# A change to a kernel

A Trainium2 kernel in Tile. Each change is traced through the code before it is run; then its result is given, and at the end why.

## The inputs

The reference program's inputs, by name, type and shape:

~~~text
x: float32 [128, 128, 256]
adj: int32 [128, 128, 128]
L0_gnn_W: float32 [256, 256]
L0_gnn_a_src: float32 [4, 64]
L0_gnn_a_dst: float32 [4, 64]
L1_gnn_weight: float32 [3, 256, 256]
L1_gnn_w_ih: float32 [768, 256]
L1_gnn_w_hh: float32 [768, 256]
L1_gnn_b_ih: float32 [768]
L1_gnn_b_hh: float32 [768]
L2_gnn_adj: float32 [1]
L2_gnn_weight: float32 [4, 256, 256]
L2_gnn_bias: float32 [256]
L3_gnn_W: float32 [256, 256]
L3_gnn_a: float32 [1, 512]
~~~

## The kernel

This version passes the check below.

~~~python
from contextlib import ExitStack
import concourse.bass as bass
import concourse.tile as tile
from concourse import mybir
from concourse.bass import ts
from concourse.masks import make_identity
from concourse._compat import with_exitstack
F32 = mybir.dt.float32
BF16 = mybir.dt.bfloat16
I32 = mybir.dt.int32
AF = mybir.ActivationFunctionType
ALU = mybir.AluOpType
AX = mybir.AxisListType
P = 128
N = 128
D = 256
C = D // P
H, F = 4, 64
L = 3
R = 4
G = 4
EPS = 1e-5
SLOPE = 0.2
NEG = -1e30
@with_exitstack
def kernel_body(ctx: ExitStack, tc: tile.TileContext, a: dict, out: bass.AP):
    nc = tc.nc
    x, adj = a["x"], a["adj"]
    B = x.shape[0]
    NG = B // G
    cp = ctx.enter_context(tc.tile_pool(name="const", bufs=1))
    sp = ctx.enter_context(tc.tile_pool(name="work", bufs=1))
    pp = ctx.enter_context(tc.tile_pool(name="psum", bufs=4, space=bass.MemoryType.PSUM))
    def bank(*shape, tag="ps"):
        t = pp.tile([P, 512], F32, tag=tag, name=tag)
        n = 1
        for s in shape:
            n *= s
        if len(shape) == 1:
            return t[:, :n]
        names = "abcd"[: len(shape)]
        sizes = {k: s for k, s in zip(names[1:], shape[1:])}
        return t[:, :n].rearrange(f"p ({' '.join(names)}) -> p {' '.join(names)}", **sizes)
    def matmul(ps, lhsT, rhs, start=True, stop=True):
        nc.tensor.matmul(ps, lhsT, rhs, start=start, stop=stop)
    def transpose(ps, src):
        nc.tensor.transpose(ps, src, ident)
    ident = cp.tile([P, P], F32, tag="ident", name="ident")
    make_identity(nc, ident)
    neghalf = cp.tile([P, G], F32, tag="neghalf", name="neghalf")
    nc.gpsimd.memset(neghalf, -0.5)
    negone = cp.tile([P, 1], F32, tag="negone", name="negone")
    nc.gpsimd.memset(negone, -1.0)
    unmet = cp.tile([P, NG], F32, tag="unmet", name="unmet")
    def load_inputs(g, graphs=None):
        graphs = slice(g * G, (g + 1) * G) if graphs is None else graphs
        xt = sp.tile([P, G, D], F32, tag="x0", name=f"x0_{g}", bufs=2)
        at = sp.tile([P, G, N], I32, tag="adj", name=f"adj_{g}", bufs=4)
        nc.sync.dma_start(xt, x[graphs].rearrange("g n d -> n g d"))
        nc.sync.dma_start(at, adj[graphs].rearrange("g n m -> n g m"))
        return xt, at
    w0 = cp.tile([P, C, D + 2 * H], F32, tag="w0", name="w0")
    nc.sync.dma_start(w0[:, :, :D], a["L0_gnn_W"].rearrange("(c p) o -> p c o", p=P))
    vec = sp.tile([P, 4, D], F32, tag="elu", name="vec", bufs=2)
    nc.sync.dma_start(vec[:, 0, :], a["L0_gnn_a_src"].rearrange("h f -> (h f)").partition_broadcast(P))
    nc.sync.dma_start(vec[:, 1, :], a["L0_gnn_a_dst"].rearrange("h f -> (h f)").partition_broadcast(P))
    nc.sync.dma_start(vec[:, 2, :], a["L3_gnn_a"][0, :D].partition_broadcast(P))
    nc.sync.dma_start(vec[:, 3, :], a["L3_gnn_a"][0, D:].partition_broadcast(P))
    queued = {0: load_inputs(0)}
    w1 = []
    for l, tag in enumerate(("hr", "xb", "x3T")):
        w1.append(sp.tile([P, C, D], F32, tag=tag, name=f"w1_{l}"))
        nc.scalar.dma_start(w1[l], a["L1_gnn_weight"][l].rearrange("(c p) o -> p c o", p=P))
    wih = []
    for e, tag in enumerate(("wh3", "x3")):
        wih.append(sp.tile([P, 3 * D], F32, tag=tag, name=f"wih_{e}"))
        nc.scalar.dma_start(wih[e], a["L1_gnn_w_ih"][e * P : (e + 1) * P, :])
    whh = cp.tile([P, C, 3 * D], F32, tag="whh", name="whh")
    nc.scalar.dma_start(whh, a["L1_gnn_w_hh"].rearrange("(c p) o -> p c o", p=P))
    bih = cp.tile([P, 3 * C], F32, tag="bih", name="bih")
    nc.scalar.dma_start(bih, a["L1_gnn_b_ih"])
    bhh = cp.tile([P, 3 * C], F32, tag="bhh", name="bhh")
    nc.scalar.dma_start(bhh, a["L1_gnn_b_hh"])
    w2 = cp.tile([P, R, C, D], F32, tag="w2", name="w2")
    nc.scalar.dma_start(w2, a["L2_gnn_weight"].rearrange("r (c p) o -> p r c o", p=P))
    b2 = cp.tile([P, D], F32, tag="b2", name="b2")
    nc.scalar.dma_start(b2, a["L2_gnn_bias"].partition_broadcast(P))
    w3 = cp.tile([P, C, D + 2], F32, tag="w3", name="w3")
    nc.scalar.dma_start(w3[:, :, :D], a["L3_gnn_W"].rearrange("(c p) o -> p c o", p=P))
    for c in range(C):
        for i in range(4):
            w, nh = (w0, H) if i < 2 else (w3, 1)
            prod = sp.tile([P, D], F32, tag="n", name=f"prod_{c}_{i}", bufs=2)
            nc.vector.tensor_mul(prod, w[:, c, :D], vec[:, i, :])
            lo = D + i % 2 * nh
            nc.vector.tensor_reduce(w[:, c, lo : lo + nh], prod.rearrange("p (h f) -> p h f", h=nh), AX.X, ALU.add)
    identb = cp.tile([P, P], BF16, tag="identb", name="identb")
    nc.vector.tensor_copy(identb, ident)
    picks = {}
    for S in (G * H, G):
        one = sp.tile([3 * S, S], F32, tag="pick", name=f"one_{S}", bufs=2)
        nc.vector.tensor_add(one, ident[: 3 * S, :S], ident[: 3 * S, S : 2 * S])
        nc.vector.tensor_add(one, one, ident[: 3 * S, 2 * S : 3 * S])
        picks[S] = cp.tile([3 * S, S, P], BF16, tag=f"pick{S}", name=f"pick_{S}")
        nc.vector.tensor_copy(picks[S], one.unsqueeze(2).to_broadcast([3 * S, S, P]))
    bhalf = cp.tile([P, 2 * C], F32, tag="bhalf", name="bhalf")
    nc.vector.tensor_add(bhalf, bih[:, : 2 * C], bhh[:, : 2 * C])
    nc.vector.tensor_scalar(bhalf, bhalf, 0.5, None, ALU.mult)
    bhn = cp.tile([P, C], F32, tag="bhn", name="bhn")
    nc.vector.tensor_scalar(bhn, bhh[:, 2 * C :], 0.5, None, ALU.mult)
    wc = cp.tile([P, L, C, 3 * D], F32, tag="wc", name="wc")
    def fold_weights():
        for l in range(L):
            w1T = sp.tile([P, C, D], F32, tag="agT", name=f"w1T_{l}", bufs=4)
            for e in range(C):
                ps = bank(C, P)
                for c in range(C):
                    transpose(ps[:, c, :], w1[l][:, c, ts(e, P)])
                nc.scalar.copy(w1T[:, e, :].rearrange("p (c d) -> p c d", c=C), ps)
            for c in range(C):
                for lo, hi in ((0, 512), (512, 3 * D)):
                    ps = bank(hi - lo)
                    for e in range(C):
                        matmul(ps, w1T[:, e, ts(c, P)], wih[e][:, lo:hi], start=e == 0, stop=e == C - 1)
                    nc.vector.tensor_copy(wc[:, l, c, lo:hi], ps)
    def transposed(src, tag, name, bufs=1):
        t = sp.tile([P, C, G * N], F32, tag=tag, name=name, bufs=bufs)
        for c in range(C):
            ps = bank(G, N)
            for g in range(G):
                transpose(ps[:, g, :], src[:, g, ts(c, P)])
            nc.scalar.copy(t[:, c, :].rearrange("p (g n) -> p g n", g=G), ps)
        return t
    def layernorm(y, tag, name, bufs=1):
        st = sp.tile([P, G, 6], F32, tag="st", name=f"st_{name}", bufs=2)
        mv = sp.tile([P, G, 2], F32, tag="mv", name=f"mv_{name}", bufs=2)
        rs = sp.tile([P, G], F32, tag="rs", name=f"rs_{name}", bufs=2)
        mr = sp.tile([P, G], F32, tag="mr", name=f"mr_{name}", bufs=2)
        o = sp.tile([P, G, D], F32, tag=tag, name=name, bufs=bufs)
        for g in range(G):
            nc.vector.bn_stats(st[:, g, :], y[:, g, :])
        for g in range(G):
            nc.vector.bn_aggr(mv[:, g, :], st[:, g, :])
        nc.vector.tensor_scalar(rs, mv[:, :, 1], EPS, None, ALU.add)
        nc.gpsimd.tensor_tensor(rs, rs, neghalf, ALU.pow)
        nc.vector.scalar_tensor_tensor(mr, mv[:, :, 0], -1.0, rs, ALU.mult, ALU.mult)
        for g in range(G):
            nc.scalar.activation(
                o[:, g, :], y[:, g, :], AF.Identity, bias=mr[:, g : g + 1], scale=rs[:, g : g + 1]
            )
        return o
    def residual_elu(h, xin, name):
        t = sp.tile([P, G, D], F32, tag="elu", name=f"elu_{name}", bufs=2)
        for k in range(0, G, 2):
            s = slice(k, k + 2)
            nc.vector.tensor_scalar(t[:, s], h[:, s], 0.0, None, ALU.min)
            nc.scalar.activation(t[:, s], t[:, s], AF.Exp)
            nc.vector.scalar_tensor_tensor(t[:, s], h[:, s], 0.0, t[:, s], ALU.max, ALU.add)
            nc.vector.scalar_tensor_tensor(h[:, s], t[:, s], -1.0, xin[:, s], ALU.add, ALU.add)
        return h
    def softmax_unscaled(em, nm, den, cols):
        nc.vector.scalar_tensor_tensor(em, em, SLOPE, em, ALU.mult, ALU.max)
        nc.vector.tensor_reduce(nm[:, cols], em, AX.X, ALU.max, negate=True)
        for r, i in enumerate(range(cols.start, cols.stop)):
            nc.scalar.activation(
                em[:, r, :], em[:, r, :], AF.Exp, bias=nm[:, i : i + 1], accum_out=den[:, i : i + 1]
            )
    def split(cols, name):
        g, h = cols.shape[1], cols.shape[2]
        t = sp.tile([P, 3, g, h], BF16, tag="split", name=f"split_{name}", bufs=2)
        r = sp.tile([P, g, h], F32, tag="rest", name=f"rest_{name}", bufs=2)
        nc.vector.tensor_copy(t[:, 0], cols)
        nc.vector.tensor_sub(r, cols, t[:, 0])
        nc.vector.tensor_copy(t[:, 1], r)
        nc.vector.tensor_sub(t[:, 2], r, t[:, 1])
        return t.rearrange("p k g h -> p (k g h)")
    def as_rows(cols, name):
        k = cols.shape[1]
        ps = pp.tile([P, 1024], BF16, tag="ps", name="psb")[:k, :N]
        nc.tensor.transpose(ps, cols, identb)
        rows = sp.tile([k, N], BF16, tag="rows", name=f"rows_{name}", bufs=2)
        nc.scalar.copy(rows, ps)
        return rows
    def absent(adj_t, name):
        nbias = sp.tile([P, G, N], F32, tag="nbias", name=f"nbias_{name}", bufs=2)
        nc.vector.tensor_scalar(nbias, adj_t, 0.0, NEG, ALU.is_le, ALU.mult)
        return nbias
    def head(st, inputs):
        g0 = st["g"]
        x0, adj_t = inputs()
        st["adj"] = adj_t
        if st["relations"] < R:
            above = sp.tile([P, G, N], F32, tag="adj_f", name=f"above_{g0}")
            nc.scalar.activation(above, adj_t, AF.Relu, bias=negone, accum_out=unmet[:, g0 : g0 + 1])
        nbias = absent(adj_t, f"0_{g0}")
        xT = transposed(x0, "x0T", f"x0T_{g0}")
        wh = sp.tile([P, G, D + 2 * H], F32, tag="wh0", name=f"wh0_{g0}")
        for g in range(G):
            ps = bank(D + 2 * H)
            for c in range(C):
                matmul(ps, xT[:, c, ts(g, N)], w0[:, c, :], start=c == 0, stop=c == C - 1)
            nc.scalar.copy(wh[:, g, :], ps)
        parts = split(wh[:, :, D + H :], f"0_{g0}")
        yield
        rows = as_rows(parts, f"0_{g0}")
        em = sp.tile([P, G, H, N], F32, tag="em", name=f"em0_{g0}")
        nm = sp.tile([P, G * H], F32, tag="nm", name=f"nm0_{g0}", bufs=2)
        den = sp.tile([P, G * H], F32, tag="den", name=f"den0_{g0}", bufs=2)
        for g in range(G):
            ps = bank(H, N)
            for h in range(H):
                matmul(ps[:, h, :], picks[G * H][:, g * H + h, :], rows)
            for h in range(H):
                nc.vector.scalar_tensor_tensor(
                    em[:, g, h, :], ps[:, h, :], wh[:, g, D + h : D + h + 1], nbias[:, g, :], ALU.add, ALU.add
                )
            softmax_unscaled(em[:, g], nm, den, slice(g * H, (g + 1) * H))
        yield
        y = sp.tile([P, G, D], F32, tag="y", name=f"y0_{g0}", bufs=3)
        for k in range(0, G, 2):
            aTs = []
            for g in range(k, k + 2):
                ps = bank(H, N)
                for h in range(H):
                    transpose(ps[:, h, :], em[:, g, h, :])
                aT = sp.tile([P, H, N], F32, tag="aT", name=f"aT0_{g0}_{g}", bufs=3)
                nc.vector.tensor_copy(aT, ps)
                aTs.append(aT)
            cols = slice(k * H, (k + 2) * H)
            nc.vector.reciprocal(den[:, cols], den[:, cols])
            ps = bank(2, H, F)
            for i, aT in enumerate(aTs):
                for h in range(H):
                    matmul(ps[:, i, h, :], aT[:, h, :], wh[:, k + i, ts(h, F)])
            nc.vector.tensor_tensor(
                y[:, k : k + 2, :].rearrange("p g (h f) -> p (g h) f", h=H),
                ps.rearrange("p g h f -> p (g h) f"),
                den[:, cols].unsqueeze(2).to_broadcast([P, 2 * H, F]),
                ALU.mult,
            )
            if k + 2 < G:
                yield
        residual_elu(y, x0, f"0_{g0}")
        st["x1"] = layernorm(y, "x1", f"x1_{g0}", bufs=2)
        edge = sp.tile([P, G, N], F32, tag="edge", name=f"edge_{g0}", bufs=2)
        nc.vector.tensor_scalar(edge, adj_t, 0.0, None, ALU.not_equal)
        st["edge"] = edge
        yield
    def neighbours(src, edge, c, name):
        agT = sp.tile([P, G * N], F32, tag="agT", name=name, bufs=4)
        ps = bank(G, N)
        for g in range(G):
            matmul(ps[:, g, :], src[:, g, :], edge[:, g, :])
        nc.vector.tensor_copy(agT, ps.rearrange("p g n -> p (g n)"))
        return agT
    def body(st):
        g0, x1, edge = st["g"], st["x1"], st["edge"]
        hT = transposed(x1, "hT", f"h0T_{g0}", bufs=3)
        agT = [neighbours(x1[:, :, ts(c, P)], edge, c, f"agT0{c}_{g0}") for c in range(C)]
        for l in range(L):
            last = l == L - 1
            hn = sp.tile([P, C, G * N], F32, tag="hT", name=f"h{l + 1}T_{g0}", bufs=3)
            ag_next = []
            def turn(c, hn=hn, ag_next=ag_next, l=l):
                ps = bank(G, N)
                for g in range(G):
                    transpose(ps[:, g, :], hn[:, c, ts(g, N)])
                hN = sp.tile([P, G, N], F32, tag="hN", name=f"h{l + 1}N{c}_{g0}", bufs=3)
                nc.scalar.copy(hN, ps)
                ag_next.append(neighbours(hN, edge, c, f"agT{l + 1}{c}_{g0}"))
            for c in range(C):
                parts = (
                    (0, (whh, wc[:, l])),
                    (1, (whh, wc[:, l])),
                    (2, (whh,)),
                    (2, (wc[:, l],)),
                )
                gates = [bank(G * N, tag="gate") for _ in parts]
                halves = ((0,), (1,)) if c == 0 else ((0, 1),)
                for ks in halves:
                    for ps, (sel, ws) in zip(gates, parts):
                        for k in ks:
                            for w in ws:
                                s = hT[:, k, :] if w is whh else agT[k]
                                matmul(
                                    ps, w[:, k, ts(sel * C + c, P)], s,
                                    start=k == 0 and w is ws[0], stop=k == C - 1 and w is ws[-1],
                                )
                    if len(ks) == 1 and ks[0] == 0 and l > 0:
                        yield
                        turn_last(1)
                rz = sp.tile([P, 2, G * N], F32, tag="rz", name=f"rz{l}{c}_{g0}", bufs=2)
                for sel in range(2):
                    b = bhalf[:, sel * C + c : sel * C + c + 1]
                    nc.scalar.activation(rz[:, sel, :], gates[sel], AF.Tanh, bias=b, scale=0.5)
                n = sp.tile([P, G * N], F32, tag="n", name=f"n{l}{c}_{g0}", bufs=2)
                nc.scalar.activation(n, gates[2], AF.Identity, bias=bhn[:, c : c + 1], scale=0.5)
                nc.vector.scalar_tensor_tensor(n, rz[:, 0, :], 1.0, n, ALU.add, ALU.mult)
                nc.vector.tensor_add(n, n, gates[3])
                nc.scalar.activation(n, n, AF.Tanh, bias=bih[:, 2 * C + c : 2 * C + c + 1])
                d = sp.tile([P, G * N], F32, tag="d", name=f"d{l}{c}_{g0}", bufs=2)
                nc.gpsimd.tensor_sub(d, hT[:, c, :], n)
                nc.vector.scalar_tensor_tensor(d, rz[:, 1, :], 1.0, d, ALU.add, ALU.mult)
                nc.vector.scalar_tensor_tensor(hn[:, c, :], d, 0.5, n, ALU.mult, ALU.add)
                if c == 0:
                    yield
            if not last:
                turn(0)
            turn_last = turn
            hT, agT = hn, ag_next
        st["h"] = hT
        yield
    def tail(st):
        g0, x1, hT, adj_t, relations = st["g"], st["x1"], st["h"], st["adj"], st["relations"]
        y = sp.tile([P, G, D], F32, tag="y", name=f"y1_{g0}", bufs=3)
        for c in range(C):
            ps = bank(G, N)
            for g in range(G):
                transpose(ps[:, g, :], hT[:, c, ts(g, N)])
            nc.vector.tensor_add(y[:, :, ts(c, P)], ps, x1[:, :, ts(c, P)])
        adj_f = sp.tile([P, G, N], F32, tag="adj_f", name=f"adj_f_{g0}")
        nc.gpsimd.tensor_copy(adj_f, adj_t)
        x2 = layernorm(y, "x2", f"x2_{g0}")
        xb = sp.tile([P, G, D], F32, tag="xb", name=f"xb_{g0}")
        for g in range(G):
            nc.gpsimd.tensor_add(xb[:, g, :], x2[:, g, :], b2)
        yield
        rel = sp.tile([P, G, relations, N], F32, tag="em3" if relations == 1 else "em", name=f"rel_{g0}", bufs=2 if relations == 1 else 1)
        ps = bank(G, N)
        for g in range(G):
            transpose(ps[:, g, :], adj_f[:, g, :])
        for r in range(relations):
            nc.vector.tensor_scalar(rel[:, :, r, :], ps, float(r + 1), None, ALU.is_equal)
        y = sp.tile([P, G, D], F32, tag="y", name=f"y2_{g0}", bufs=3)
        step = G // relations
        for k in range(0, G, step):
            hr = sp.tile([P, C, step, relations, N], F32, tag="hr", name=f"hr_{g0}_{k}")
            for c in range(C):
                ps = bank(step, relations, N)
                for g in range(k, k + step):
                    matmul(ps[:, g - k], x2[:, g, ts(c, P)], rel[:, g, :relations, :])
                nc.scalar.copy(hr[:, c], ps)
            if k + step == G:
                yield
            for pair in range(k, k + step, 2):
                graphs = range(pair, min(pair + 2, k + step))
                ps = bank(len(graphs), D)
                for i in graphs:
                    for r in range(relations):
                        for c in range(C):
                            matmul(
                                ps[:, i - pair, :],
                                hr[:, c, i - k, r, :],
                                w2[:, r, c, :],
                                start=r == 0 and c == 0,
                                stop=r == relations - 1 and c == C - 1,
                            )
                s = slice(graphs.start, graphs.stop)
                nc.vector.tensor_add(y[:, s, :], ps, xb[:, s, :])
        x3 = layernorm(y, "x3", f"x3_{g0}")
        nbias = absent(adj_t, f"3_{g0}")
        yield
        xT = transposed(x3, "x3T", f"x3T_{g0}")
        wh = sp.tile([P, G, D + 2], F32, tag="wh3", name=f"wh3_{g0}")
        for g in range(G):
            ps = bank(D + 2)
            for c in range(C):
                matmul(ps, xT[:, c, ts(g, N)], w3[:, c, :], start=c == 0, stop=c == C - 1)
            nc.scalar.copy(wh[:, g, :], ps)
        parts = split(wh[:, :, D + 1 :], f"3_{g0}")
        yield
        rows = as_rows(parts, f"3_{g0}")
        em = sp.tile([P, G, N], F32, tag="em3", name=f"em3_{g0}", bufs=2)
        nm = sp.tile([P, G], F32, tag="nm", name=f"nm3_{g0}", bufs=2)
        den = sp.tile([P, G], F32, tag="den", name=f"den3_{g0}", bufs=2)
        ps = bank(G, N)
        for g in range(G):
            matmul(ps[:, g, :], picks[G][:, g, :], rows)
        for g in range(G):
            nc.vector.scalar_tensor_tensor(
                em[:, g, :], ps[:, g, :], wh[:, g, D : D + 1], nbias[:, g, :], ALU.add, ALU.add
            )
        softmax_unscaled(em, nm, den, slice(0, G))
        nc.vector.reciprocal(den, den)
        yield
        aT = sp.tile([P, G, N], F32, tag="aT", name=f"aT3_{g0}", bufs=3)
        ps = bank(G, N)
        for g in range(G):
            transpose(ps[:, g, :], em[:, g, :])
        nc.scalar.copy(aT, ps)
        yield
        y = sp.tile([P, G, D], F32, tag="y", name=f"y3_{g0}", bufs=3)
        for k in range(0, G, 2):
            ps = bank(2, D)
            for g in range(k, k + 2):
                matmul(ps[:, g - k, :], aT[:, g, :], wh[:, g, :D])
            nc.vector.tensor_tensor(
                y[:, k : k + 2, :], ps, den[:, k : k + 2].unsqueeze(2).to_broadcast([P, 2, D]), ALU.mult
            )
        residual_elu(y, x3, f"3_{g0}")
        o = layernorm(y, "o", f"o_{g0}", bufs=2)
        st["store"](o)
        yield
    PERIOD = "bethbehbetbhthbbt"
    def start(g0):
        st = {"g": g0, "relations": 1}
        def inputs():
            got = queued.pop(g0)
            if g0 + 1 < NG:
                queued[g0 + 1] = load_inputs(g0 + 1)
            return got
        def store(o):
            nc.sync.dma_start(out[g0 * G : (g0 + 1) * G].rearrange("g n d -> n g d"), o)
        st["store"] = store
        return st, head(st, inputs)
    def step(gen):
        if gen is not None:
            next(gen, None)
    st, h = start(0)
    step(h)
    step(h)
    fold_weights()
    for _ in h:
        pass
    states = {0: st}
    t = e = None
    for p in range(NG + 2):
        b = body(states[p]) if p < NG else None
        e, t = t, tail(states.pop(p - 1)) if 0 < p <= NG else None
        h = None
        if p + 1 < NG:
            states[p + 1], h = start(p + 1)
        for which in PERIOD:
            step({"b": b, "h": h, "t": t, "e": e}[which])
    total = sp.tile([P, 1], F32, tag="total", name="total")
    nc.vector.tensor_reduce(total, unmet, AX.X, ALU.add)
    ones = sp.tile([P, 1], F32, tag="ones", name="ones")
    nc.vector.memset(ones, 1.0)
    ps = bank(1)
    matmul(ps[:1, :], total, ones)
    again = sp.tile([1, 1], I32, tag="again", name="again")
    nc.vector.tensor_scalar(again, ps[:1, :], 0.0, None, ALU.is_gt)
    redo = nc.values_load(again[:1, :1], min_val=0, max_val=1)
    with tc.If(redo > 0):
        with tc.For_i(0, B, G) as first:
            def inputs():
                return load_inputs("all", bass.ds(first, G))
            def store(o):
                nc.sync.dma_start(out[bass.ds(first, G)].rearrange("g n d -> n g d"), o)
            st = {"g": "all", "relations": R, "store": store}
            for stage in (lambda: head(st, inputs), lambda: body(st), lambda: tail(st)):
                for _ in stage():
                    pass
_INS = [
    "x", "adj", "L0_gnn_W", "L0_gnn_a_src", "L0_gnn_a_dst", "L1_gnn_weight", "L1_gnn_w_ih", "L1_gnn_w_hh",
    "L1_gnn_b_ih", "L1_gnn_b_hh", "L2_gnn_weight", "L2_gnn_bias", "L3_gnn_W", "L3_gnn_a",
]
_OUT = ((128, 128, 256), "float32")
def kernel(**inputs):
    import numpy as _np
    import concourse.bacc as _bacc
    import concourse.tile as _tile
    from concourse import mybir as _mybir
    from concourse.bass_utils import run_bass_kernel_spmd as _run
    laid = {name: _np.asarray(inputs[name]) for name in _INS}
    for name in ("L1_gnn_w_ih", "L1_gnn_w_hh", "L3_gnn_W"):
        laid[name] = laid[name].T
    for name in ("L1_gnn_b_ih", "L1_gnn_b_hh"):
        laid[name] = laid[name].reshape(-1, P).T
    nc = _bacc.Bacc("TRN2", target_bir_lowering=False, num_devices=1)
    arrays, args = {}, {}
    for name in _INS:
        v = _np.ascontiguousarray(laid[name])
        arrays[f"in_{name}_dram"] = v
        args[name] = nc.dram_tensor(
            f"in_{name}_dram", v.shape, _mybir.dt.from_np(v.dtype), kind="ExternalInput"
        ).ap()
    shape, dtype = _OUT
    out = nc.dram_tensor("out_0_dram", shape, _mybir.dt.from_np(_np.dtype(dtype)), kind="ExternalOutput").ap()
    with _tile.TileContext(nc) as tc:
        kernel_body(tc, args, out)
    r = _run(nc, [arrays], core_ids=[0])
    return r.results[0]["out_0_dram"]
~~~

## The check

Each version is built for the chip and then run in the instruction-level simulator with its race detector on. The run must end, and the outputs must be finite and agree with the reference within bounds. A version can fail by a data race, a semaphore race, a deadlock, NaN or inf, wrong values, a read of memory that it has not written, or a refusal by the build. The simulator fills memory that was never written with NaN and refuses most reads of bytes that still belong to an earlier tile. Tile gives a tile its slot at its first write; tiles of one tag take their slots in the order in which the code first writes them, while other ready work may be reordered; a deadlock over slots is found when the kernel is built.

## Change 1, to the kernel above

~~~diff
--- before.py
+++ after.py
@@ -18,6 +18,7 @@
 H, F = 4, 64
 L = 3
 R = 4
+Q = 32
 G = 4
 EPS = 1e-5
 SLOPE = 0.2
@@ -30,6 +31,7 @@
     NG = B // G
     cp = ctx.enter_context(tc.tile_pool(name="const", bufs=1))
     sp = ctx.enter_context(tc.tile_pool(name="work", bufs=1))
+    dp = ctx.enter_context(tc.tile_pool(name="scratch", bufs=2, space=bass.MemoryType.DRAM))
     pp = ctx.enter_context(tc.tile_pool(name="psum", bufs=4, space=bass.MemoryType.PSUM))
     def bank(*shape, tag="ps"):
         t = pp.tile([P, 512], F32, tag=tag, name=tag)
@@ -52,21 +54,44 @@
     negone = cp.tile([P, 1], F32, tag="negone", name="negone")
     nc.gpsimd.memset(negone, -1.0)
     unmet = cp.tile([P, NG], F32, tag="unmet", name="unmet")
-    def load_inputs(g, graphs=None):
-        graphs = slice(g * G, (g + 1) * G) if graphs is None else graphs
-        xt = sp.tile([P, G, D], F32, tag="x0", name=f"x0_{g}", bufs=2)
+    def squares(t, src):
+        for b in range(P // Q):
+            nc.sync.dma_start(
+                t[ts(b, Q)].rearrange("r (i s) -> r i s", s=Q),
+                src.rearrange("(i r) m -> r i m", r=Q)[:, :, ts(b, Q)],
+            )
+    def turned_squares(src, name):
+        a, b = src.shape[1], src.shape[2]
+        d = dp.tile([a * b * P, P], F32, tag="turn", name=f"d_{name}", bufs=4)
+        nc.sync.dma_start(d.rearrange("(a b p) m -> p a b m", a=a, b=b), src)
+        t = sp.tile([P, a * b * P], F32, tag="sq", name=f"sq_{name}", bufs=4)
+        squares(t, d)
+        return t
+    def load_adj(g, graphs):
         at = sp.tile([P, G, N], I32, tag="adj", name=f"adj_{g}", bufs=4)
+        nc.sync.dma_start(at, adj[graphs].rearrange("g n m -> n g m"))
+        return at
+    def load_rows(g, graphs):
+        xt = sp.tile([P, G, D], F32, tag="x0", name=f"x0_{g}")
         nc.sync.dma_start(xt, x[graphs].rearrange("g n d -> n g d"))
-        nc.sync.dma_start(at, adj[graphs].rearrange("g n m -> n g m"))
-        return xt, at
+        return xt
+    def load_x_squares(g, graphs):
+        t = sp.tile([P, C, G * N], F32, tag="x0s", name=f"x0s_{g}")
+        for c in range(C):
+            squares(t[:, c, :], x[graphs].rearrange("g n d -> (g n) d")[:, ts(c, P)])
+        return t
+    def load_adj_squares(g, graphs):
+        t = sp.tile([P, G * N], I32, tag="adj_s", name=f"adj_s_{g}")
+        squares(t, adj[graphs].rearrange("g n m -> (g n) m"))
+        return t
+    queued = {0: (load_adj(0, slice(0, G)), load_x_squares(0, slice(0, G)))}
     w0 = cp.tile([P, C, D + 2 * H], F32, tag="w0", name="w0")
     nc.sync.dma_start(w0[:, :, :D], a["L0_gnn_W"].rearrange("(c p) o -> p c o", p=P))
-    vec = sp.tile([P, 4, D], F32, tag="elu", name="vec", bufs=2)
+    vec = sp.tile([P, 4, D], F32, tag="y", name="vec", bufs=2)
     nc.sync.dma_start(vec[:, 0, :], a["L0_gnn_a_src"].rearrange("h f -> (h f)").partition_broadcast(P))
     nc.sync.dma_start(vec[:, 1, :], a["L0_gnn_a_dst"].rearrange("h f -> (h f)").partition_broadcast(P))
     nc.sync.dma_start(vec[:, 2, :], a["L3_gnn_a"][0, :D].partition_broadcast(P))
     nc.sync.dma_start(vec[:, 3, :], a["L3_gnn_a"][0, D:].partition_broadcast(P))
-    queued = {0: load_inputs(0)}
     w1 = []
     for l, tag in enumerate(("hr", "xb", "x3T")):
         w1.append(sp.tile([P, C, D], F32, tag=tag, name=f"w1_{l}"))
@@ -81,8 +106,11 @@
     nc.scalar.dma_start(bih, a["L1_gnn_b_ih"])
     bhh = cp.tile([P, 3 * C], F32, tag="bhh", name="bhh")
     nc.scalar.dma_start(bhh, a["L1_gnn_b_hh"])
-    w2 = cp.tile([P, R, C, D], F32, tag="w2", name="w2")
-    nc.scalar.dma_start(w2, a["L2_gnn_weight"].rearrange("r (c p) o -> p r c o", p=P))
+    w2 = cp.tile([P, C, D], F32, tag="w2", name="w2")
+    def load_w2(t, r):
+        nc.scalar.dma_start(t, a["L2_gnn_weight"][r].rearrange("(c p) o -> p c o", p=P))
+        return t
+    load_w2(w2, 0)
     b2 = cp.tile([P, D], F32, tag="b2", name="b2")
     nc.scalar.dma_start(b2, a["L2_gnn_bias"].partition_broadcast(P))
     w3 = cp.tile([P, C, D + 2], F32, tag="w3", name="w3")
@@ -123,13 +151,9 @@
                     for e in range(C):
                         matmul(ps, w1T[:, e, ts(c, P)], wih[e][:, lo:hi], start=e == 0, stop=e == C - 1)
                     nc.vector.tensor_copy(wc[:, l, c, lo:hi], ps)
-    def transposed(src, tag, name, bufs=1):
+    def transposed(squares, tag, name, bufs=1):
         t = sp.tile([P, C, G * N], F32, tag=tag, name=name, bufs=bufs)
-        for c in range(C):
-            ps = bank(G, N)
-            for g in range(G):
-                transpose(ps[:, g, :], src[:, g, ts(c, P)])
-            nc.scalar.copy(t[:, c, :].rearrange("p (g n) -> p g n", g=G), ps)
+        nc.vector.transpose(t.rearrange("p c m -> p (c m)"), squares)
         return t
     def layernorm(y, tag, name, bufs=1):
         st = sp.tile([P, G, 6], F32, tag="st", name=f"st_{name}", bufs=2)
@@ -150,13 +174,13 @@
             )
         return o
     def residual_elu(h, xin, name):
-        t = sp.tile([P, G, D], F32, tag="elu", name=f"elu_{name}", bufs=2)
         for k in range(0, G, 2):
             s = slice(k, k + 2)
-            nc.vector.tensor_scalar(t[:, s], h[:, s], 0.0, None, ALU.min)
-            nc.scalar.activation(t[:, s], t[:, s], AF.Exp)
-            nc.vector.scalar_tensor_tensor(t[:, s], h[:, s], 0.0, t[:, s], ALU.max, ALU.add)
-            nc.vector.scalar_tensor_tensor(h[:, s], t[:, s], -1.0, xin[:, s], ALU.add, ALU.add)
+            t = sp.tile([P, 2, D], F32, tag="elu", name=f"elu_{name}_{k}", bufs=3)
+            nc.vector.tensor_scalar(t, h[:, s], 0.0, None, ALU.min)
+            nc.scalar.activation(t, t, AF.Exp)
+            nc.vector.scalar_tensor_tensor(t, h[:, s], 0.0, t, ALU.max, ALU.add)
+            nc.vector.scalar_tensor_tensor(h[:, s], t, -1.0, xin[:, s], ALU.add, ALU.add)
         return h
     def softmax_unscaled(em, nm, den, cols):
         nc.vector.scalar_tensor_tensor(em, em, SLOPE, em, ALU.mult, ALU.max)
@@ -186,14 +210,14 @@
         nc.vector.tensor_scalar(nbias, adj_t, 0.0, NEG, ALU.is_le, ALU.mult)
         return nbias
     def head(st, inputs):
-        g0 = st["g"]
-        x0, adj_t = inputs()
+        g0, graphs = st["g"], st["graphs"]
+        adj_t, x0s = inputs()
         st["adj"] = adj_t
+        xT = transposed(x0s.rearrange("p c m -> p (c m)"), "x0T", f"x0T_{g0}")
         if st["relations"] < R:
-            above = sp.tile([P, G, N], F32, tag="adj_f", name=f"above_{g0}")
+            above = sp.tile([P, G, N], F32, tag="adj_T", name=f"above_{g0}")
             nc.scalar.activation(above, adj_t, AF.Relu, bias=negone, accum_out=unmet[:, g0 : g0 + 1])
         nbias = absent(adj_t, f"0_{g0}")
-        xT = transposed(x0, "x0T", f"x0T_{g0}")
         wh = sp.tile([P, G, D + 2 * H], F32, tag="wh0", name=f"wh0_{g0}")
         for g in range(G):
             ps = bank(D + 2 * H)
@@ -203,35 +227,33 @@
         parts = split(wh[:, :, D + H :], f"0_{g0}")
         yield
         rows = as_rows(parts, f"0_{g0}")
-        em = sp.tile([P, G, H, N], F32, tag="em", name=f"em0_{g0}")
         nm = sp.tile([P, G * H], F32, tag="nm", name=f"nm0_{g0}", bufs=2)
         den = sp.tile([P, G * H], F32, tag="den", name=f"den0_{g0}", bufs=2)
-        for g in range(G):
-            ps = bank(H, N)
-            for h in range(H):
-                matmul(ps[:, h, :], picks[G * H][:, g * H + h, :], rows)
-            for h in range(H):
-                nc.vector.scalar_tensor_tensor(
-                    em[:, g, h, :], ps[:, h, :], wh[:, g, D + h : D + h + 1], nbias[:, g, :], ALU.add, ALU.add
-                )
-            softmax_unscaled(em[:, g], nm, den, slice(g * H, (g + 1) * H))
-        yield
-        y = sp.tile([P, G, D], F32, tag="y", name=f"y0_{g0}", bufs=3)
+        ems = []
         for k in range(0, G, 2):
-            aTs = []
+            em = sp.tile([P, 2, H, N], F32, tag="em", name=f"em0_{g0}_{k}", bufs=2)
             for g in range(k, k + 2):
                 ps = bank(H, N)
                 for h in range(H):
-                    transpose(ps[:, h, :], em[:, g, h, :])
-                aT = sp.tile([P, H, N], F32, tag="aT", name=f"aT0_{g0}_{g}", bufs=3)
-                nc.vector.tensor_copy(aT, ps)
-                aTs.append(aT)
+                    matmul(ps[:, h, :], picks[G * H][:, g * H + h, :], rows)
+                for h in range(H):
+                    nc.vector.scalar_tensor_tensor(
+                        em[:, g - k, h, :], ps[:, h, :], wh[:, g, D + h : D + h + 1], nbias[:, g, :], ALU.add, ALU.add
+                    )
+                softmax_unscaled(em[:, g - k], nm, den, slice(g * H, (g + 1) * H))
+            ems.append(turned_squares(em, f"em0_{g0}_{k}"))
+        x0 = load_rows(g0, graphs)
+        yield
+        y = sp.tile([P, G, D], F32, tag="y", name=f"y0_{g0}", bufs=2)
+        for k in range(0, G, 2):
+            aT = sp.tile([P, 2, H, N], F32, tag="aT", name=f"aT0_{g0}_{k}", bufs=2)
+            nc.vector.transpose(aT.rearrange("p g h n -> p (g h n)"), ems[k // 2])
             cols = slice(k * H, (k + 2) * H)
             nc.vector.reciprocal(den[:, cols], den[:, cols])
             ps = bank(2, H, F)
-            for i, aT in enumerate(aTs):
+            for i in range(2):
                 for h in range(H):
-                    matmul(ps[:, i, h, :], aT[:, h, :], wh[:, k + i, ts(h, F)])
+                    matmul(ps[:, i, h, :], aT[:, i, h, :], wh[:, k + i, ts(h, F)])
             nc.vector.tensor_tensor(
                 y[:, k : k + 2, :].rearrange("p g (h f) -> p (g h) f", h=H),
                 ps.rearrange("p g h f -> p (g h) f"),
@@ -242,6 +264,7 @@
                 yield
         residual_elu(y, x0, f"0_{g0}")
         st["x1"] = layernorm(y, "x1", f"x1_{g0}", bufs=2)
+        st["x1s"] = turned_squares(st["x1"].rearrange("p g (c m) -> p c g m", c=C), f"x1_{g0}")
         edge = sp.tile([P, G, N], F32, tag="edge", name=f"edge_{g0}", bufs=2)
         nc.vector.tensor_scalar(edge, adj_t, 0.0, None, ALU.not_equal)
         st["edge"] = edge
@@ -255,7 +278,7 @@
         return agT
     def body(st):
         g0, x1, edge = st["g"], st["x1"], st["edge"]
-        hT = transposed(x1, "hT", f"h0T_{g0}", bufs=3)
+        hT = transposed(st["x1s"], "hT", f"h0T_{g0}", bufs=3)
         agT = [neighbours(x1[:, :, ts(c, P)], edge, c, f"agT0{c}_{g0}") for c in range(C)]
         for l in range(L):
             last = l == L - 1
@@ -265,7 +288,7 @@
                 ps = bank(G, N)
                 for g in range(G):
                     transpose(ps[:, g, :], hn[:, c, ts(g, N)])
-                hN = sp.tile([P, G, N], F32, tag="hN", name=f"h{l + 1}N{c}_{g0}", bufs=3)
+                hN = sp.tile([P, G, N], F32, tag="hN", name=f"h{l + 1}N{c}_{g0}", bufs=2)
                 nc.scalar.copy(hN, ps)
                 ag_next.append(neighbours(hN, edge, c, f"agT{l + 1}{c}_{g0}"))
             for c in range(C):
@@ -276,17 +299,17 @@
                     (2, (wc[:, l],)),
                 )
                 gates = [bank(G * N, tag="gate") for _ in parts]
-                halves = ((0,), (1,)) if c == 0 else ((0, 1),)
-                for ks in halves:
+                order = [(k, w) for k in range(C) for w in (whh, wc[:, l])]
+                cuts = (order[:2], order[2:3], order[3:]) if c == 0 else (order,)
+                for some in cuts:
                     for ps, (sel, ws) in zip(gates, parts):
-                        for k in ks:
-                            for w in ws:
+                        for k, w in some:
+                            if (w is whh and ws[0] is whh) or (w is not whh and ws[-1] is not whh):
+                                first = k == 0 and (w is whh) == (ws[0] is whh)
+                                final = k == C - 1 and (w is whh) == (ws[-1] is whh)
                                 s = hT[:, k, :] if w is whh else agT[k]
-                                matmul(
-                                    ps, w[:, k, ts(sel * C + c, P)], s,
-                                    start=k == 0 and w is ws[0], stop=k == C - 1 and w is ws[-1],
-                                )
-                    if len(ks) == 1 and ks[0] == 0 and l > 0:
+                                matmul(ps, w[:, k, ts(sel * C + c, P)], s, start=first, stop=final)
+                    if some is cuts[0] and c == 0 and l > 0:
                         yield
                         turn_last(1)
                 rz = sp.tile([P, 2, G * N], F32, tag="rz", name=f"rz{l}{c}_{g0}", bufs=2)
@@ -312,33 +335,31 @@
         yield
     def tail(st):
         g0, x1, hT, adj_t, relations = st["g"], st["x1"], st["h"], st["adj"], st["relations"]
-        y = sp.tile([P, G, D], F32, tag="y", name=f"y1_{g0}", bufs=3)
-        for c in range(C):
-            ps = bank(G, N)
-            for g in range(G):
-                transpose(ps[:, g, :], hT[:, c, ts(g, N)])
-            nc.vector.tensor_add(y[:, :, ts(c, P)], ps, x1[:, :, ts(c, P)])
-        adj_f = sp.tile([P, G, N], F32, tag="adj_f", name=f"adj_f_{g0}")
-        nc.gpsimd.tensor_copy(adj_f, adj_t)
+        h3s = turned_squares(hT.rearrange("p c (g n) -> p c g n", g=G), f"h3_{g0}")
+        adj_s = load_adj_squares(g0, st["graphs"])
+        h3 = sp.tile([P, C, G, P], F32, tag="x2", name=f"h3_{g0}")
+        nc.vector.transpose(h3.rearrange("p c g m -> p (c g m)"), h3s)
+        y = sp.tile([P, G, D], F32, tag="y", name=f"y1_{g0}", bufs=2)
+        rows_of = "p g (c m) -> p g c m"
+        nc.gpsimd.tensor_add(y.rearrange(rows_of, c=C), h3.rearrange("p c g m -> p g c m"), x1.rearrange(rows_of, c=C))
         x2 = layernorm(y, "x2", f"x2_{g0}")
         xb = sp.tile([P, G, D], F32, tag="xb", name=f"xb_{g0}")
         for g in range(G):
             nc.gpsimd.tensor_add(xb[:, g, :], x2[:, g, :], b2)
         yield
-        rel = sp.tile([P, G, relations, N], F32, tag="em3" if relations == 1 else "em", name=f"rel_{g0}", bufs=2 if relations == 1 else 1)
-        ps = bank(G, N)
-        for g in range(G):
-            transpose(ps[:, g, :], adj_f[:, g, :])
-        for r in range(relations):
-            nc.vector.tensor_scalar(rel[:, :, r, :], ps, float(r + 1), None, ALU.is_equal)
-        y = sp.tile([P, G, D], F32, tag="y", name=f"y2_{g0}", bufs=3)
+        adj_T = sp.tile([P, G, N], I32, tag="adj_T", name=f"adj_T_{g0}")
+        nc.vector.transpose(adj_T.rearrange("p g n -> p (g n)"), adj_s)
+        y = sp.tile([P, G, D], F32, tag="y", name=f"y2_{g0}", bufs=2)
         step = G // relations
         for k in range(0, G, step):
+            rel = sp.tile([P, step, relations, N], F32, tag="rel", name=f"rel_{g0}_{k}")
+            for r in range(relations):
+                nc.vector.tensor_scalar(rel[:, :, r, :], adj_T[:, k : k + step, :], float(r + 1), None, ALU.is_equal)
             hr = sp.tile([P, C, step, relations, N], F32, tag="hr", name=f"hr_{g0}_{k}")
             for c in range(C):
                 ps = bank(step, relations, N)
                 for g in range(k, k + step):
-                    matmul(ps[:, g - k], x2[:, g, ts(c, P)], rel[:, g, :relations, :])
+                    matmul(ps[:, g - k], x2[:, g, ts(c, P)], rel[:, g - k])
                 nc.scalar.copy(hr[:, c], ps)
             if k + step == G:
                 yield
@@ -347,20 +368,22 @@
                 ps = bank(len(graphs), D)
                 for i in graphs:
                     for r in range(relations):
+                        w = w2 if r == 0 else load_w2(sp.tile([P, C, D], F32, tag="w2r", name=f"w2r_{r}_{i}"), r)
                         for c in range(C):
                             matmul(
                                 ps[:, i - pair, :],
                                 hr[:, c, i - k, r, :],
-                                w2[:, r, c, :],
+                                w[:, c, :],
                                 start=r == 0 and c == 0,
                                 stop=r == relations - 1 and c == C - 1,
                             )
                 s = slice(graphs.start, graphs.stop)
                 nc.vector.tensor_add(y[:, s, :], ps, xb[:, s, :])
         x3 = layernorm(y, "x3", f"x3_{g0}")
+        x3s = turned_squares(x3.rearrange("p g (c m) -> p c g m", c=C), f"x3_{g0}")
         nbias = absent(adj_t, f"3_{g0}")
         yield
-        xT = transposed(x3, "x3T", f"x3T_{g0}")
+        xT = transposed(x3s, "x3T", f"x3T_{g0}")
         wh = sp.tile([P, G, D + 2], F32, tag="wh3", name=f"wh3_{g0}")
         for g in range(G):
             ps = bank(D + 2)
@@ -370,7 +393,7 @@
         parts = split(wh[:, :, D + 1 :], f"3_{g0}")
         yield
         rows = as_rows(parts, f"3_{g0}")
-        em = sp.tile([P, G, N], F32, tag="em3", name=f"em3_{g0}", bufs=2)
+        em = sp.tile([P, G, N], F32, tag="em3", name=f"em3_{g0}")
         nm = sp.tile([P, G], F32, tag="nm", name=f"nm3_{g0}", bufs=2)
         den = sp.tile([P, G], F32, tag="den", name=f"den3_{g0}", bufs=2)
         ps = bank(G, N)
@@ -383,13 +406,13 @@
         softmax_unscaled(em, nm, den, slice(0, G))
         nc.vector.reciprocal(den, den)
         yield
-        aT = sp.tile([P, G, N], F32, tag="aT", name=f"aT3_{g0}", bufs=3)
+        aT = sp.tile([P, G, N], F32, tag="aT3", name=f"aT3_{g0}")
         ps = bank(G, N)
         for g in range(G):
             transpose(ps[:, g, :], em[:, g, :])
         nc.scalar.copy(aT, ps)
         yield
-        y = sp.tile([P, G, D], F32, tag="y", name=f"y3_{g0}", bufs=3)
+        y = sp.tile([P, G, D], F32, tag="y", name=f"y3_{g0}", bufs=2)
         for k in range(0, G, 2):
             ps = bank(2, D)
             for g in range(k, k + 2):
@@ -398,40 +421,44 @@
                 y[:, k : k + 2, :], ps, den[:, k : k + 2].unsqueeze(2).to_broadcast([P, 2, D]), ALU.mult
             )
         residual_elu(y, x3, f"3_{g0}")
-        o = layernorm(y, "o", f"o_{g0}", bufs=2)
+        o = layernorm(y, "o", f"o_{g0}")
         st["store"](o)
         yield
-    PERIOD = "bethbehbetbhthbbt"
+    PERIOD = "btebabtatbeebhbth"
     def start(g0):
-        st = {"g": g0, "relations": 1}
+        st = {"g": g0, "graphs": slice(g0 * G, (g0 + 1) * G), "relations": 1}
         def inputs():
             got = queued.pop(g0)
             if g0 + 1 < NG:
-                queued[g0 + 1] = load_inputs(g0 + 1)
+                graphs = slice((g0 + 1) * G, (g0 + 2) * G)
+                queued[g0 + 1] = (load_adj(g0 + 1, graphs), load_x_squares(g0 + 1, graphs))
             return got
         def store(o):
-            nc.sync.dma_start(out[g0 * G : (g0 + 1) * G].rearrange("g n d -> n g d"), o)
+            nc.sync.dma_start(out[st["graphs"]].rearrange("g n d -> n g d"), o)
         st["store"] = store
         return st, head(st, inputs)
     def step(gen):
         if gen is not None:
             next(gen, None)
-    st, h = start(0)
-    step(h)
-    step(h)
+    states, heads = {}, {}
+    states[0], heads[0] = start(0)
+    step(heads[0])
+    step(heads[0])
     fold_weights()
-    for _ in h:
+    states[1], heads[1] = start(1)
+    step(heads[1])
+    for _ in heads.pop(0):
         pass
-    states = {0: st}
-    t = e = None
+    step(heads[1])
+    t = None
     for p in range(NG + 2):
         b = body(states[p]) if p < NG else None
         e, t = t, tail(states.pop(p - 1)) if 0 < p <= NG else None
-        h = None
-        if p + 1 < NG:
-            states[p + 1], h = start(p + 1)
+        if p + 2 < NG:
+            states[p + 2], heads[p + 2] = start(p + 2)
+        turns = {"b": b, "h": heads.get(p + 2), "a": heads.pop(p + 1, None), "t": t, "e": e}
         for which in PERIOD:
-            step({"b": b, "h": h, "t": t, "e": e}[which])
+            step(turns[which])
     total = sp.tile([P, 1], F32, tag="total", name="total")
     nc.vector.tensor_reduce(total, unmet, AX.X, ALU.add)
     ones = sp.tile([P, 1], F32, tag="ones", name="ones")
@@ -443,11 +470,12 @@
     redo = nc.values_load(again[:1, :1], min_val=0, max_val=1)
     with tc.If(redo > 0):
         with tc.For_i(0, B, G) as first:
+            graphs = bass.ds(first, G)
             def inputs():
-                return load_inputs("all", bass.ds(first, G))
+                return load_adj("all", graphs), load_x_squares("all", graphs)
             def store(o):
-                nc.sync.dma_start(out[bass.ds(first, G)].rearrange("g n d -> n g d"), o)
-            st = {"g": "all", "relations": R, "store": store}
+                nc.sync.dma_start(out[graphs].rearrange("g n d -> n g d"), o)
+            st = {"g": "all", "graphs": graphs, "relations": R, "store": store}
             for stage in (lambda: head(st, inputs), lambda: body(st), lambda: tail(st)):
                 for _ in stage():
                     pass
~~~

### Trace

1. The diff in order.
   - `Q = 32` and a DRAM pool `dp` are added.
   - `load_inputs` is split into `load_adj` (tag adj, 4), `load_rows` (x0, now 1), `load_x_squares` (x0s, 1) and `load_adj_squares` (adj_s, 1). `squares` and `turned_squares` are new (DRAM tag turn 4, SBUF tag sq 4).
   - `vec` moves to tag y (2). `w2` keeps one relation; w2r holds the others.
   - `transposed` becomes a VectorE transpose.
   - elu becomes [P,2,D] with 3 slots. em halves, with 2 slots. aT is [P,2,H,N] with 2 slots. y and hN have 2.
   - The gate matmuls are cut differently.
   - The tail uses h3, adj_T and rel; em3, aT3 and o have 1 slot each.
   - PERIOD, the prelude and the period loop now run heads two periods ahead. The fallback passes `graphs`.

2. Does `squares` plus a block transpose give a real transpose? The DMA sets t[32b+r, 32i+s] = src[32i+r, 32b+s]. The Trainium skill's VectorE page says that engine's transpose works on independent 32×32 blocks. The result is out[32b+s, 32i+r] = src[32i+r, 32b+s], which is src transposed. For x, i runs 0..15 over 512 rows and each c fills t[:, c, :], so xT[m, c, g·128+n] = x[g, n, c·128+m]. The index question closes on the `"(i r) m -> r i m"` view.

3. Does `turned_squares` keep the order of blocks? d's row is (a b p). For em, a=2 and b=H, so aT[j, g, h, i] = em[i, g, h, j], the operand the matmul used before. For x1, the view `p g (c m) -> p c g m` gives rows (c g n), and hT needs [m, c, (g n)]. For h3, rows (c g m) turned give [n, c, g, m], and `tensor_add` views it as p g c m. The shapes agree. d is written by its own DMA before `squares(t, d)` reads it.

4. Do the gate accumulations still start and stop correctly? order is (0,whh),(0,wc),(1,whh),(1,wc). For gates 0 and 1, first is (0,whh) and final is (1,wc). Gate 2 takes only whh, with start at k=0 and stop at k=1. Gate 3 takes only wc, likewise. In the cuts, agT[1] is first used in order[3:], after `turn_last(1)` has appended it. Each gate has its own bank.

5. Space, in bytes per partition, with small tiles rounded to 32.
   - Const: ident 512, three small tiles 192, w0 2112, whh 6144, bih and bhh 64, w2 2048, b2 1024, w3 2080, identb 256, picks 5120, bhalf and bhn 64, wc 18432. Total 38048.
   - Work: adj 8192, x0 4096, x0s 4096, adj_s 2048, sq 16384, y 8192, hr, xb, x3T and x3 16384, wh3 4128, n 4096, pick 128, agT 8192, layernorm statistics 384, elu 6144, split and rest 320, rows 512, nbias 4096, adj_T 2048, x0T 4096, wh0 4224, nm and den 256, em 8192, aT 8192, x1 8192, edge 4096, hT 12288, hN 4096, rz 8192, d 4096, x2 4096, rel, w2r, em3 and aT3 8192, o 4096, the last three 96. Total 171840.
   - The sum is 209888. The skill's SBUF page gives about 208 KiB usable, so about 2,900 remain.

6. The steps of each generator. A head has four: h1 ends after `parts`, h2 after `x0 = load_rows(...)`, h3 after the half k=0, h4 after edge. A body has six and a tail seven. In "btebabtatbeebhbth" there are six b, four t, three e, two a and two h, so each generator finishes. Head p+2 takes h1 and h2 in period p, and h3 and h4 as "a" in period p+1.

7. Do single-slot tags survive a steady period? wh0 of head p+2 is first written at turn 14; head p+1 last reads its own at turn 8. x0 is loaded at turn 17 and its predecessor is read by turn 8. adj holds p, p+1, p+2 and p+3 after turn 14, and adj of p-1 is last read at turn 9, so four slots suffice. y is taken at turns 2, 5, 9 and 12, with at most two live. The x0s load of g+1 stands in the code before the transpose of g; that transpose needs nothing from the load, so it runs and frees the slot. The steady period holds.

8. Does the prelude keep that order? The lines run `step(heads[0])` twice, `fold_weights()`, `states[1], heads[1] = start(1)`, `step(heads[1])`, and only then `for _ in heads.pop(0)`. So h1 of head 1 precedes h3 and h4 of head 0. h1 writes `wh = sp.tile([P, G, D + 2 * H], F32, tag="wh0", ...)` with no bufs, in a pool with `bufs=1`. Head 0 still reads its wh0 in h3 and h4: `matmul(ps[:, i, h, :], aT[:, i, h, :], wh[:, k + i, ts(h, F)])`. The first `nc.scalar.copy(wh[:, g, :], ps)` of head 1 must therefore wait for those matmuls of head 0.

9. Can head 0's matmuls overtake? Their operands are available: aT comes from ems of h2, and wh0_0 is full. They need `ps = bank(2, H, F)`, tag ps, with 4 slots. In code order the preceding ps tiles are the four `bank(D + 2 * H)` of head 1, g = 0..3. Their matmuls need only x0T and w0, and x0T's earlier tile is free after head 0's h1. So these four tiles take all four ps slots once fold_weights's tiles drain. Each is released only by its copy into wh0_1.

10. The cycle: copy of g=0 into wh0_1 → release of wh0_0 → head 0's matmuls at k=0 and k=2 → a fifth ps slot → release of a head 1 ps tile → copy into wh0_1. Reordering cannot help, because tiles of one tag are first written in code order, so head 0's bank stays fifth. With three or fewer head 1 tiles one slot would remain; G = 4 fills them exactly. The gate tag is separate and lends nothing.

11. Remaining places, briefly. x0T, nbias and split in head 1's h1 have room or free predecessors. In the fallback, a w2r load waits at most for the matmuls of the w2r tile before it, which do not depend on it, and rel and hr are rewritten per k after their reads.

12. Weighing: the indices, accumulation flags and space hold as traced. The prelude's early h1 of head 1 closes a cycle between the single wh0 slot and the four ps slots, independent of schedule. It is met when the build assigns slots, before any data flows. The transpose's operand rules rank below it as a possible refusal. The forecast is a slot deadlock found by the build.

Verdict before the run: it deadlocks (chance of passing: 4 in 100).

### Result

The version deadlocked.

~~~text
DeadlockException: Deadlock detected!
Tile x0_1_545 (needed by I-546, InstDMACopy from kernel.py::76) is waiting for a slot of tag 'x0' of pool 'work' (bufs=1); all of that tag's slots are held by x0_0_280.
Tile edge_2_1233 (needed by I-1234, InstTensorScalarPtr from kernel.py::269) is waiting for a slot of tag 'edge' of pool 'work' (bufs=2); all of that tag's slots are held by edge_0_461, edge_1_741.
Tile nbias_3_0_1274 (needed by I-1275, InstTensorScalarPtr from kernel.py::210) is waiting for a slot of tag 'nbias' of pool 'work' (bufs=2); all of that tag's slots are held by nbias_0_1_372, nbias_0_2_843.
Tile wh0_1_374 (needed by I-378, InstTensorCopy from kernel.py::226) is waiting for a slot of tag 'wh0' of pool 'work' (bufs=1); all of that tag's slots are held by wh0_0_175.
Tile ps_401 (needed by I-402, InstMatmult from kernel.py::47) is waiting for a slot of tag 'ps' (without tag= or offset=, a tile's tag is its name) of pool 'psum' (bufs=4); all of that tag's slots are held by ps_375, ps_379, ps_383, ps_387.
Tile adj_4_1361 (needed by I-1362, InstDMACopy from kernel.py::72) is waiting for a slot of tag 'adj' of pool 'work' (bufs=4); all of that tag's slots are held by adj_0_76, adj_1_158, adj_2_357, adj_3_828.
Tile x0s_4_1363 (needed by I-1364, InstDMACopy from kernel.py::59) is waiting for a slot of tag 'x0s' of pool 'work' (bufs=1); all of that tag's slots are held by x0s_3_830.
Tile x0T_3_1372 (needed by I-1373, InstStreamTranspose from kernel.py::156) is waiting for a slot of tag 'x0T' of pool 'work' (bufs=1); all of that tag's slots are held by x0T_2_839.
Tile rel_1_0_1749 (needed by I-1750, InstTensorScalarPtr from kernel.py::357) is waiting for a slot of tag 'rel' of pool 'work' (bufs=1); all of that tag's slots are held by rel_0_0_1168.
Tile adj_s_3_2846 (needed by I-2847, InstDMACopy from kernel.py::59) is waiting for a slot of tag 'adj_s' of pool 'work' (bufs=1); all of that tag's slots are held by adj_s_2_2218.
[cut]
~~~

## Trying a fix

Steps 8 to 10 found it. Their cycle is the message's wh0_1_374, held off by wh0_0_175, and ps_401, held off by ps_375, ps_379, ps_383 and ps_387. The prelude must finish head 0 before head 1's first step, as the period's order does.

~~~diff
--- before.py
+++ after.py
@@ -446,8 +446,8 @@
     step(heads[0])
     fold_weights()
+    for _ in heads.pop(0):
+        pass
     states[1], heads[1] = start(1)
     step(heads[1])
-    for _ in heads.pop(0):
-        pass
     step(heads[1])
     t = None
~~~

Head 0's last reads of wh0 and x0 now precede head 1's tiles, so its banks come before the four that filled ps. No space is added, and head 1 still enters period 0 two steps in. One later wait remains: x3 of tail p-1 is written at turn 9, before its predecessor's last read at turn 12. The second y slot and free ps banks should resolve it. Other risks are a refused transpose or fallback access. Chance of passing: 82 in 100.

The patched version was refused by the build.

~~~text
ValueError: Unable to balance aps with more than 3 dims for APs d_x1_all_20532 and x1_all_20516 with shapes [128, 8, 1, 128] and [128, 2, 4, 128]; aps [[128, 128], [16384, 8], [1, 1], [1, 128]] and [[1024, 128], [128, 2], [256, 4], [1, 128]]
  Generated at kernel.py:66
  line 508, in kernel: with _tile.TileContext(nc) as tc:
~~~

### A second try, on top of the first

The slot deadlock no longer shows; the build now meets a refusal further on. The message names `d_x1_all` and `x1_all`, at the first DMA of `turned_squares`. Its source `p g (c m) -> p c g m` steps 1024 over 128 partitions, 128 over two c, 256 over four g and 1 over 128 columns. Since 2 * 128 is not 4 * 256, c and g cannot merge, so four dims remain on the source side where three are allowed. The new helper and its permuted callers set this off. A repair must give each DMA one block dim. One DMA per a does so, with dims p, b and m on both sides. Placed in the helper, it also mends the same slip for every `x1` and for `x3`; `em` and `hT` merge already.

~~~diff
--- before.py
+++ after.py
@@ -64,5 +64,7 @@
         a, b = src.shape[1], src.shape[2]
         d = dp.tile([a * b * P, P], F32, tag="turn", name=f"d_{name}", bufs=4)
-        nc.sync.dma_start(d.rearrange("(a b p) m -> p a b m", a=a, b=b), src)
+        blocks = d.rearrange("(a b p) m -> p a b m", a=a, b=b)
+        for i in range(a):
+            nc.sync.dma_start(blocks[:, i], src[:, i])
         t = sp.tile([P, a * b * P], F32, tag="sq", name=f"sq_{name}", bufs=4)
         squares(t, d)
~~~

Each DMA now has three dims on both sides: 128 partitions, four blocks and 128 columns. The a loop covers both halves of d once, so `squares` reads the same bytes, after both writes. Slots and space stay as they were; only the count of DMAs grows. `squares` itself has three dims. A further refusal behind this one, or a difference in the values never yet compared, is the remaining risk. Chance of passing: 77 in 100.

The patched version passed the check.

The run confirms both patches together; the patched version was not run on a chip. They cure the faults and keep the transposes. Given up are the overlap of head 1's first stage with head 0's end, and the single DMA that `em` and `hT` allowed; splitting only the `x1` and `x3` callers was another place. "2 * 128 is not 4 * 256" is no merge test: c's step, 128, would have to equal 4 * 256 = 1024.

## Why change 1 failed

The deciding rule, that tiles of one tag are first written in code order, is in the check's text. The first kernel was protected because its prelude finished head 0 before another head started.

The second fault has its own rule, printed in the refusal: the two access patterns of a DMA must balance in at most three dims. Adjacent dims with counts above 1 merge only where the outer step equals the inner count times the inner step. The first kernel had no `turned_squares`: it turned `x1` and `x3` with TensorE, so no DMA carried their permuted view. Its DMAs of `x`, `adj` and `out` needed only partition, graph and column.

On a chip. The build stops while the instructions are being ordered, so no program exists and nothing reaches a chip.

The trace in hindsight. Steps 8 to 10 decided the deadlock: one wh0 slot, four `ps` slots, and head 1's stage placed before head 0's end. Recounted, the generators take four, six and seven steps, PERIOD gives 6 b, 4 t, 3 e, 2 a and 2 h, and the space total is 209888 bytes.

Step 3 compared the order of blocks in `turned_squares` but did not count the dims that its DMA needs for the permuted views. The deadlock hid that refusal.

The patched version keeps the VectorE transposes and PERIOD, and it passed. So the check settles the doubt of step 12 about the transpose's operand rules, and the steady order of step 7 holds in the build.

To carry over. When a change starts the next item's stage before the current item's stages finish, list each tag whose slots the unfinished stages still hold when the early stage first writes it. Then count whether the early stage's tiles, placed earlier in the code, can fill every slot of another tag that those unfinished stages need. For each new DMA, merge the dims that can merge, split each side where the other needs it, and count the rest; equal shapes alone do not make it legal.
